# A change to a kernel

A Trainium2 kernel in raw Bass. Each change is traced through the code before it is run; then its result is given, and at the end why.

## The inputs

From the reference program:

~~~python
kernel_name = 'mk_gnn_preln_d4_gnn_r32_7301e0'
~~~

The reference program's inputs, by name, type and shape:

~~~text
x: float32 [3125, 128]
src: int32 [50000]
dst: int32 [50000]
edge_weight: float32 [50000]
L0_gnn_W: float32 [4, 128]
L0_gnn_a: float32 [4, 256]
L2_gnn_W1: float32 [8, 128, 64]
L2_gnn_a1: float32 [8, 128]
L2_gnn_W2: float32 [512, 128]
L2_gnn_a2: float32 [256]
L3_gnn_W1: float32 [128, 256]
L3_gnn_b1: float32 [256]
L3_gnn_g1: float32 [256]
L3_gnn_be1: float32 [256]
L3_gnn_W2: float32 [256, 256]
L3_gnn_b2: float32 [256]
L3_gnn_g2: float32 [256]
L3_gnn_be2: float32 [256]
L3_gnn_W3: float32 [256, 128]
L3_gnn_b3: float32 [128]
~~~

## The kernel

This version passes the check below. Parts that the changes do not touch are left out, as marked.

~~~python
from contextlib import ExitStack
import concourse.bass as bass
from concourse import mybir
F32 = mybir.dt.float32
F16 = mybir.dt.float16
BF16 = mybir.dt.bfloat16
I32 = mybir.dt.int32
ALU = mybir.AluOpType
ACT = mybir.ActivationFunctionType
AX = mybir.AxisListType
P = 128
N = 3125
D = 128
E = 50000
NB = -(-N // P)
# ... lines 16 to 24 left out
class Ctx:
    spent = []
    def __init__(self, nc, stack, stage):
        self.nc, self.stack, self.stage, self.sems = nc, stack, stage, []
# ... lines 29 to 31 left out
    def sb(self, name, shape, dt=F32):
        return self.stack.enter_context(self.nc.sbuf_tensor(f"{self.stage}_{name}", shape, dt))
# ... lines 34 to 36 left out
    def gather_sem(self, name):
        self.by_gather.append(self.sem(name))
# ... lines 39 to 41 left out
    def sem(self, name):
        self.sems.append(self.nc.alloc_semaphore(f"{self.stage}_{name}"))
        return self.sems[-1]
# ... lines 45 to 49 left out
    for sem in Ctx.spent:
        if sem in Ctx.by_gather:
# ... lines 52 to 54 left out
def prepare_edges(nc, src, dst, range_dram, K, h, gam, feat, sums, passed, rec_dram):
    with ExitStack() as stack:
# ... lines 57 to 73 left out
        v, rows_ready, turned, spread = c.sem("v"), c.sem("rows_ready"), c.sem("turned"), c.sem("spread")
        diag_ready, out_ready, stored, fetched = c.sem("diag_ready"), c.sem("out_ready"), c.sem("stored"), c.sem("fetched")
        kept, made = c.gather_sem("kept"), c.sem("made")
# ... lines 77 to 93 left out
        def _(pool):
# ... lines 95 to 101 left out
            for b in range(NB):
                pool.wait_ge(made, b // RECORD_GROUP + 1)
                pool.indirect_dma_start(rec_dram, bass.IndirectOffsetOnAxis(ap=K["order"][:, b:b + 1], axis=0),
                                        feat[:, b, 0, :], None).then_inc(kept, 16)
            pool.wait_ge(kept, 16 * NB)
        @block.vector
        def _(dve):
            done = [0]
            def step(ins):
                done[0] += 1
                ins.then_inc(v, 1)
                dve.wait_ge(v, done[0])
# ... lines 114 to 145 left out
            dve.wait_ge(spread, 1)
# ... lines 147 to 167 left out
        def _(pe):
# ... lines 169 to 178 left out
            last.then_inc(spread, 1)
# ... lines 180 to 189 left out
        self.eng, self.sem, self.n = eng, sem, 0
# ... lines 191 to 196 left out
        self.tile, self.sem, self.n = tile, sem, 0
# ... lines 198 to 203 left out
        self.eng, self.sem, self.n = eng, sem, 0
# ... lines 205 to 237 left out
def layer_norm(nc, K, h, stage, sums, passed, w, a_all, wa, w_dram, a_dram):
    with ExitStack() as stack:
        c = Ctx(nc, stack, stage)
        heads, _, F = w_dram.shape
        sq = c.sb("sq", [P, NB, D])
        product = c.sb("product", [P, heads, 2, F])
        mean, var, rstd = c.sb("mean", [P, NB]), c.sb("var", [P, NB]), c.sb("rstd", [P, NB])
# ... lines 245 to 249 left out
        def _(dve):
            step = Chain(dve, v)
            step(dve.tensor_reduce(mean[:, :], x[:, :, :], AX.X, ALU.add))
            step(dve.tensor_scalar(mean[:, :], mean[:, :], 1.0 / D, None, ALU.mult))
            step(dve.tensor_tensor(hd, x[:, :, :], mean[:, :].unsqueeze(2).to_broadcast([P, NB, D]), ALU.subtract))
            step(dve.tensor_tensor(sq[:, :, :], hd, hd, ALU.mult))
            step(dve.tensor_reduce(var[:, :], sq[:, :, :], AX.X, ALU.add))
            step(dve.tensor_scalar(var[:, :], var[:, :], 1.0 / D, 1e-5, ALU.mult, ALU.add))
# ... lines 258 to 272 left out
        def _(act):
# ... lines 274 to 276 left out
            act.activation(rstd[:, :], var[:, :], ACT.Sqrt).then_inc(a, 1)
HIGH_BITS = -4096
TANH_ONE = 7.99881172180175781
def halves(step, dve, a, high, low):
    step(dve.tensor_scalar(high.bitcast(I32), a.bitcast(I32), HIGH_BITS, None, ALU.bitwise_and))
    step(dve.tensor_tensor(low, a, high, ALU.subtract))
def product_error(step, dve, p, error, a2, b2, tmp):
    (ah, al), (bh, bl) = a2, b2
    step(dve.tensor_tensor(error, ah, bh, ALU.mult))
    step(dve.tensor_tensor(error, error, p, ALU.subtract))
# ... lines 287 to 289 left out
def add_product_once(step, dve, out, c, p, error, s, t, u):
    step(dve.tensor_tensor(s, p, c, ALU.add))
    step(dve.tensor_tensor(t, s, p, ALU.subtract))
    step(dve.tensor_tensor(u, s, t, ALU.subtract))
    step(dve.tensor_tensor(u, p, u, ALU.subtract))
    step(dve.tensor_tensor(t, c, t, ALU.subtract))
# ... lines 296 to 298 left out
class Division:
    GROUP = 5
    GROUPS = NB // GROUP
    def __init__(self, c, a, b, small, big):
        self.a, self.b = a, b
        self.inv, self.bh, self.bl = small
        self.q, self.qh, self.ql, self.m, self.high, self.low = big
# ... lines 306 to 309 left out
    def on_vector(self, step, dve):
# ... lines 311 to 313 left out
        def high_part(g):
# ... lines 315 to 317 left out
            for w in (bh, bl):
                step(dve.tensor_tensor(self.at(m, g), self.at(qh, g), wide(w, g), ALU.mult))
                step(dve.tensor_tensor(self.at(a, g), self.at(a, g), self.at(m, g), ALU.subtract))
        def low_part(g):
            for n, product in enumerate((self.high, self.low)):
                dve.wait_ge(self.lowered, 2 * g + n + 1)
                step(dve.tensor_tensor(self.at(a, g), self.at(a, g), self.at(product, g), ALU.subtract))
# ... lines 325 to 354 left out
def root_once(step, dve, root, v, cols):
    inv, rh, rl, e, m = (t[:, :] for t in cols)
    r, v = root[:, :], v[:, :]
    for last in (False, True):
# ... lines 359 to 362 left out
        step(dve.tensor_tensor(e, v, m, ALU.subtract))
        step(dve.scalar_tensor_tensor(m, rh, 2.0, rl, ALU.mult, ALU.mult))
        step(dve.tensor_tensor(e, e, m, ALU.subtract))
        step(dve.tensor_tensor(m, rl, rl, ALU.mult))
        step(dve.tensor_tensor(e, e, m, ALU.subtract))
        step(dve.scalar_tensor_tensor(m, e, 0.5, inv, ALU.mult, ALU.mult))
# ... lines 369 to 415 stand in the diff
            step(dve.tensor_scalar(h, h, 0.0, None, ALU.max))
        if beside is not None:
            @block.gpsimd
            def _(pool):
# ... lines 420 to 426 stand in the diff
    heads = w_col.shape[1]
    LANES, RING, STRIPS = 8, 4, 7
    with ExitStack() as stack:
        c = Ctx(nc, stack, "once")
# ... lines 431 to 444 left out
        acc, s, t, u = (c.sb(n, [P, 2, NB, LANES])[:, :, :, :] for n in ("acc", "s", "t", "u"))
# ... lines 446 to 449 left out
        ones, spread, record_made, numbered, parted = (c.sem(n) for n in ("ones", "spread", "record_made", "numbered", "parted"))
# ... lines 451 to 460 left out
        def _(pool):
            put_records(pool, K, table, PUT_BEFORE, ET, listed)
# ... lines 463 to 472 left out
            wait_landed(pool, listed, ET)
            pool.wait_ge(stored, 16 * NB)
        @block.tensor
        def _(pe):
# ... lines 477 to 493 left out
            for k in range(heads):
                last = pe.transpose(s_bank[0:PARTS3, k * P:(k + 1) * P], split[:, k, :, :].rearrange("p a b -> p (a b)"), ident16[:, :])
            last.then_inc(spread, 1)
# ... lines 497 to 540 left out
        def _(dve):
            step = Chain(dve, v)
            def errors(k):
                dve.wait_ge(scaled, k + 1)
                for half in range(2):
                    at = slice(half * HALF, (half + 1) * HALF)
                    step(dve.tensor_scalar(part.bitcast(I32), hh[:, at].bitcast(I32), HIGH_BITS, None, ALU.bitwise_and))
                    for side in range(2):
# ... lines 549 to 553 left out
                        step(dve.scalar_tensor_tensor(es, part, ah[:, k, side:side + 1], p_rows[:, k % 2, side, at], ALU.mult, ALU.subtract))
                        step(dve.scalar_tensor_tensor(es, part, al[:, k, side:side + 1], es, ALU.mult, ALU.add))
                    step(dve.tensor_tensor(part, hh[:, at], part, ALU.subtract))
# ... lines 557 to 562 left out
            def sums(k):
                dve.wait_ge(taken, STRIPS * (4 * k + 5))
                step(dve.tensor_copy(acc, p[:, :, :, 0:LANES]))
                for i in range(1, D // LANES):
                    at = slice(i * LANES, (i + 1) * LANES)
                    add_product_once(step, dve, acc, acc, p[:, :, :, at], e[:, :, :, at], s, t, u)
                dve.sem_inc(added, 1)
                for w in (4, 2, 1):
                    two = acc[:, :, :, 0:2 * w].rearrange("p s b (l t) -> p s b l t", t=2)
# ... lines 572 to 574 left out
                    if w > 1:
                        step(dve.tensor_copy(acc[:, :, :, 0:w], s[:, :, :, 0:w]))
# ... lines 577 to 592 left out
            for k in range(3):
                step(dve.tensor_copy(split[:, :, k, :], own[:, :, :]))
                if k < 2:
                    step(dve.tensor_tensor(own[:, :, :], own[:, :, :], split[:, :, k, :], ALU.subtract))
            dve.sem_inc(parted, 1)
            dve.memset(y_flat, 0.0)
# ... lines 599 to 605 stand in the diff
LOAD_ROWS = SLOT_ROWS // 4
GROUP_E = 8
GROUPS_E = 49
ROUND_MAGIC = 12582912.0
TOP_DEGREE = 4000.0
# ... lines 611 to 613 left out
PARTS3 = 3 * NB
def read_edges(nc, src, dst, weight, low_dram, K):
    with ExitStack() as stack:
        c = Ctx(nc, stack, "lists")
        src_i, dst_i = c.sb("src_i", [P, 4, P], I32), c.sb("dst_i", [P, 4, P], I32)
# ... lines 619 to 623 left out
        saved, spread = c.sem("saved"), c.sem("spread")
# ... lines 625 to 634 left out
        def _(sp):
# ... lines 636 to 643 left out
            for k in range(4):
                at = slice(k * 98 * P, (k + 1) * 98 * P)
                sp.dma_start(K["low_wide"][:, at], broadcast(low_dram[at])).then_inc(spread, 16)
            sp.wait_ge(spread, 64)
# ... lines 648 to 671 left out
def count_before(nc, K):
# ... lines 673 to 675 left out
    with ExitStack() as stack:
        c = Ctx(nc, stack, "count")
        hot = c.sb("hot", [P, RING, GROUP_E, P], F16)
        iota_i = c.sb("iota_i", [P, P], I32)
        iota_h = c.sb("iota_h", [P, P], F16)
        iota_p_i = c.sb("iota_p_i", [P, 1], I32)
# ... lines 682 to 734 left out
def order_nodes(nc, K, row_dram):
    ON_DVE = 12
    with ExitStack() as stack:
        c = Ctx(nc, stack, "order")
        node, node_i = c.sb("node", [P, NB]), c.sb("node_i", [P, NB], I32)
# ... lines 740 to 744 left out
        iota_i, iota_b, iota_l = c.sb("iota_i", [P, P], I32), c.sb("iota_b", [P, NB]), c.sb("iota_l", [P, P])
# ... lines 746 to 761 left out
        turned, saved, spread, spread_heard = c.sem("turned"), c.sem("saved"), c.sem("spread"), c.sem("spread_heard")
        gathered, based = c.sem("gathered"), c.sem("based")
        degree = K["carry"][:, GROUPS_E, :]
        marks = {}
# ... lines 766 to 781 left out
        def split_count(step, dve, out_r, out_k, a):
            step(dve.tensor_scalar(out_k, a, 1.0 / 2048, ROUND_MAGIC, ALU.mult, ALU.add))
            step(dve.tensor_scalar(out_k, out_k, -ROUND_MAGIC, 2048.0, ALU.add, ALU.mult))
            step(dve.tensor_tensor(out_r, a, out_k, ALU.subtract))
        @block.vector
        def _(dve):
# ... lines 788 to 793 left out
            step(dve.tensor_tensor(key[:, :], key[:, :], node[:, :], ALU.subtract))
            step(dve.tensor_scalar(low_key[:, :], key[:, :], -1.0, None, ALU.mult))
            marks["key"] = step.n
# ... lines 797 to 803 left out
            marks["turned"] = step.n
            dve.wait_ge(spread, 16)
# ... lines 806 to 820 left out
            marks["hot"] = step.n
            dve.wait_ge(gathered, 1)
            step(dve.tensor_copy(deg_s[:, :], p_valued[:, 2 * NB:3 * NB]))
            step(dve.tensor_tensor(deg_s[:, :], deg_s[:, :], p_valued[:, 3 * NB:4 * NB], ALU.add))
            marks["deg_s"] = step.n
# ... lines 826 to 833 left out
            marks["most"] = step.n
            dve.wait_ge(based, 1)
            step(dve.tensor_copy(base_row[:, :], p_base[:, 0:NB + 1]))
            step(dve.tensor_copy(K["ends"][:, :], p_ends[0:PARTS3, 0:2]))
# ... lines 838 to 841 left out
            step(dve.tensor_copy(K["passes"][:, :], total[:, :]))
# ... lines 843 to 848 left out
            step(dve.tensor_tensor(K["before"][:, :, 0:GROUP_E, :], K["before"][:, :, 0:GROUP_E, :],
                                   full.unsqueeze(2).to_broadcast([P, GROUPS_E, GROUP_E, NB]), ALU.add))
        @block.tensor
        def _(pe):
            pe.wait_ge(v, marks["key"])
            pe.transpose(p_turn[0:NB, 0:P], key[:, :], K["ident"][:, :]).then_inc(turned, 1)
            pe.wait_ge(v, marks["hot"])
# ... lines 856 to 858 left out
            last.then_inc(gathered, 1)
            pe.wait_ge(v, marks["deg_s"])
            pe.transpose(p_turn[0:NB, P:2 * P], deg_s[:, :], K["ident"][:, :]).then_inc(turned, 1)
            pe.wait_ge(shaped, 3)
            pe.wait_ge(v, marks["most"])
            clear(pe, K, p_base, NB + 1)
            clear(pe, K, p_ends, 2)
            for k in range(2):
                add_product(pe, p_base[:, 0:NB + 1], most_wide[:, k, :], below[:, :])
                add_product(pe, p_ends[0:PARTS3, 0:1], below3[:, :, :].rearrange("p a c -> p (a c)"), most_two[:, k:k + 1])
                last = add_product(pe, p_ends[0:PARTS3, 1:2], upto3[:, :, :].rearrange("p a c -> p (a c)"), most_two[:, k:k + 1])
            last.then_inc(based, 1)
        @block.sync
        def _(sp):
            sp.wait_ge(v, marks["turned"])
            sp.dma_start(row_dram.rearrange("(b p) -> b p", p=P), turned_sb[:, :]).then_inc(saved, 16)
            sp.wait_ge(saved, 16)
            sp.dma_start(key_row[:, :], broadcast(row_dram)).then_inc(spread, 16)
            sp.wait_ge(spread, 16)
# ... lines 878 to 884 left out
def wait_landed(eng, landed, count):
    for k in range(IN_FLIGHT):
        eng.wait_ge(landed[k], 16 * ((count - k + IN_FLIGHT - 1) // IN_FLIGHT))
def put_records(pool, K, table, first, end, listed):
    for t in range(first, end):
        lanes = min(P, E - t * P)
        pool.indirect_dma_start(table, bass.IndirectOffsetOnAxis(ap=K["place"][0:lanes, t:t + 1], axis=0),
                                K["record"][0:lanes, t, :], None).then_inc(listed[t % IN_FLIGHT], 16)
        K["spacing"].keep(pool)
def blank_table(nc, K, table):
    n_passes = nc.values_load(K["passes"][0:1, 0:1], min_val=1, max_val=MOST_PASSES)
    with nc.Fori(0, n_passes) as turn:
        with ExitStack() as stack:
            blanked = Ctx(nc, stack, "blank").sem("blanked")
            with nc.Block() as block:
                @block.sync
                def _(sp):
                    blank = K["zero"].bitcast(I32)[0:LOAD_ROWS, 0:2 * P]
                    sp.dma_start(slot_rows(table, turn), blank.unsqueeze(1).to_broadcast([LOAD_ROWS, 4, 2 * P])).then_inc(blanked, 16)
                    sp.wait_ge(blanked, 16)
# ... lines 905 to 910 stand in the diff
        ident16 = c.sb("ident16", [P, P], F16)
# ... lines 912 to 917 stand in the diff
        zeroed, gathered = c.sem("zeroed"), c.lanes("gathered")
        x = K["x"]
        block = stack.enter_context(nc.Block())
        tiles = GROUPS_E * GROUP_E
        def low_of(t):
            return K["low_wide"][:, t * P:(t + 1) * P]
        @block.gpsimd
        def _(pool):
# ... lines 926 to 931 left out
            for b in range(NB):
                pool.indirect_dma_start(x[:, b, :], None, x_dram, bass.IndirectOffsetOnAxis(ap=K["order"][:, b:b + 1], axis=0),
                                        bounds_check=N - 1, oob_is_err=False).then_inc(gathered[b % IN_FLIGHT], 16)
                K["spacing"].keep(pool)
            wait_landed(pool, gathered, NB)
        @block.vector
# ... lines 938 to 944 stand in the diff
                step(dve.tensor_tensor(picked[:, g % 2, :, :, :], view, hot, ALU.mult))
                dve.sem_inc(taken, 1)
# ... lines 947 to 952 stand in the diff
                if q >= EQUAL:
                    pe.wait_ge(masked, q - EQUAL + 1)
                bank = p_equal[q % EQUAL]
                pe.matmul(bank[:, :], ident16[:, :], earlier[:, :, :].rearrange("p a b -> p (a b)"), start=True, stop=True)
# ... lines 957 to 1017 left out
def ball_points(nc, K, feat, h, gam):
    with ExitStack() as stack:
        c = Ctx(nc, stack, "ball")
        big = [c.sb(f"big{k}", [P, NB, D])[:, :, :] for k in range(6)]
        acc = c.sb("acc", [P, NB, 16])
        norm, th, s2 = c.sb("norm", [P, NB]), c.sb("th", [P, NB]), c.sb("s2", [P, NB])
        cols = [c.sb(f"col{k}", [P, NB]) for k in range(5)]
        v, a = c.sem("v"), c.sem("a")
        marks = []
        division = Division(c, h[:, :, :], norm, cols[0:3], big)
        block = stack.enter_context(nc.Block())
        def wide(t):
            return t[:, :].unsqueeze(2).to_broadcast([P, NB, D])
        @block.vector
        def _(dve):
            step = Chain(dve, v)
            step(dve.tensor_tensor(big[0], h[:, :, :], h[:, :, :], ALU.mult))
            sum_by_windows(step, dve, big[0], acc, s2)
            marks.append(step.n)
            dve.wait_ge(a, 1)
            root_once(step, dve, norm, s2, cols)
            step(dve.tensor_scalar(norm[:, :], norm[:, :], 1e-15, None, ALU.max))
            step(dve.tensor_scalar(cols[0][:, :], norm[:, :], 20.0, None, ALU.min))
            marks.append(step.n)
            dve.wait_ge(a, 3)
            near, e, m = cols[0][:, :], cols[1][:, :], cols[2][:, :]
            step(dve.tensor_scalar(e, e, 1.0, None, ALU.add))
            step(dve.reciprocal(e, e))
            step(dve.tensor_scalar(e, e, -2.0, 1.0, ALU.mult, ALU.add))
            step(dve.tensor_tensor(e, e, th[:, :], ALU.subtract))
            step(dve.scalar_tensor_tensor(m, near, 1.0, e, ALU.is_ge, ALU.mult))
            step(dve.tensor_tensor(th[:, :], th[:, :], m, ALU.add))
            step(dve.scalar_tensor_tensor(th[:, :], norm[:, :], TANH_ONE, th[:, :], ALU.is_ge, ALU.max))
            step(dve.tensor_tensor(h[:, :, :], h[:, :, :], wide(th), ALU.mult))
            division.on_vector(step, dve)
            step(dve.tensor_tensor(big[0], h[:, :, :], h[:, :, :], ALU.mult))
            sum_by_lanes(step, dve, big[0], acc, s2)
            step(dve.tensor_scalar(s2[:, :], s2[:, :], -1.0, 1.0, ALU.mult, ALU.add))
            step(dve.tensor_scalar(s2[:, :], s2[:, :], 1e-15, None, ALU.max))
            step(dve.reciprocal(gam[:, :], s2[:, :]))
            step(dve.tensor_scalar(gam[:, :], gam[:, :], 2.0, None, ALU.mult))
            step(dve.tensor_scalar(feat[:, :, 0, D], gam[:, :], -1.0, None, ALU.add))
        @block.scalar
        def _(act):
            act.wait_ge(v, marks[0])
            act.activation(norm[:, :], s2[:, :], ACT.Sqrt).then_inc(a, 1)
            act.wait_ge(v, marks[1])
            act.activation(th[:, :], norm[:, :], ACT.Tanh).then_inc(a, 1)
            act.activation(cols[1][:, :], cols[0][:, :], ACT.Exp, scale=2.0).then_inc(a, 1)
            division.on_scalar(act)
def blend_and_count(nc, c, table, rec_dram, ct_dram, K, passed, sums, turn):
    PART, PARTS_KEPT, LAG = 8, 13, 3
# ... lines 1070 to 1075 left out
    raw, row_f = c.sb("raw", [LOAD_ROWS, 4, 2 * P], I32), c.sb("row_f", [LOAD_ROWS, 2, 4, P])
    live, weight = c.sb("live", [P, SLOT_ROWS]), c.sb("weight", [P, SLOT_ROWS])
    here, ends = c.sb("here", [PARTS3, SLOT_ROWS], BF16), c.sb("ends", [PARTS3, SLOT_ROWS])
    slot, when_i = c.sb("slot", [P, SLOT_ROWS], I32), c.sb("when_i", [P, SLOT_ROWS], I32)
    when, chunk_row = c.sb("when", [P, SLOT_ROWS]), c.sb("chunk_row", [1, SLOT_ROWS], I32)
# ... lines 1081 to 1085 left out
    gathered = [c.gather_sem(f"gathered{k}") for k in range(PARTS_KEPT)]
# ... lines 1087 to 1100 left out
    with nc.Block() as block:
        @block.gpsimd
        def _(pool):
            pool.iota(when_i[:, :], [[1, SLOT_ROWS]], base=0, channel_multiplier=0).then_inc(counting, 1)
            pool.wait_ge(ready, 1)
            for t in range(SLOT_ROWS):
# ... lines 1107 to 1109 left out
                pool.indirect_dma_start(got[:, t % KEPT, :], None, rec_dram,
                                        bass.IndirectOffsetOnAxis(ap=slot[:, t:t + 1], axis=0)).then_inc(gathered[part % PARTS_KEPT], 16)
# ... lines 1112 to 1114 left out
        def _(dve):
# ... lines 1116 to 1118 left out
            step(dve.tensor_scalar(ends[:, :], when[0:PARTS3, :], K["ends"][:, 1:2], None, ALU.is_lt))
            step(dve.scalar_tensor_tensor(here[:, :], when[0:PARTS3, :], K["ends"][:, 0:1], ends[:, :], ALU.is_ge, ALU.mult))
# ... lines 1121 to 1135 left out
            def add_row(t):
                part = t // PART
                if t % PART == 0:
                    dve.wait_ge(gathered[part % PARTS_KEPT], 16 * PART * (part // PARTS_KEPT + 1))
# ... lines 1140 to 1179 left out
        def _(pe):
# ... lines 1181 to 1184 left out
            pe.matmul(p_reach[:, 0:SLOT_ROWS], K["reach_rows"][:, :], here[:, :], start=True, stop=True)
# ... lines 1186 to 1211 left out
        def _(sp):
            sp.dma_start(raw[:, :, :], slot_rows(table, turn)).then_inc(loaded, 16)
# ... lines 1214 to 1218 left out
def add_midpoints(nc, K, sums):
    top = 1.0 - 1e-7
    with ExitStack() as stack:
# ... lines 1222 to 1230 left out
        def _(dve):
            step = Chain(dve, v)
            den, sign, n2, norm, u, w, t, inv, lg = (cols[n][:, :] for n in cols)
# ... lines 1234 to 1274 left out
        def _(act):
            n2, norm, u, t, lg = (cols[n][:, :] for n in ("n2", "norm", "u", "t", "lg"))
# ... lines 1277 to 1397 left out
def sum_neighbours(nc, c, table, rec_dram, K, s_rows, passed, y, turn):
    PART, HELD = 8, 8
# ... lines 1400 to 1424 left out
    gathered = [c.gather_sem(f"gathered{k}") for k in range(HELD)]
    when, here = got[:, HELD * PART - 1, 0:SLOT_ROWS], got[0:PARTS3, HELD * PART - 2, :].bitcast(BF16)[:, 0:SLOT_ROWS]
    when_i, counting = slot, c.sem("counting")
    def wait_gathered(eng, part):
        eng.wait_ge(gathered[part % HELD], (part // HELD + 1) * 16 * PART)
    def rows_of(part):
        return slice(part % HELD * PART, (part % HELD + 1) * PART)
    with nc.Block() as block:
        @block.sync
        def _(sp):
            sp.dma_start(raw[:, :, :], slot_rows(table, turn)).then_inc(loaded, 16)
        @block.gpsimd
        def _(pool):
            pool.iota(when_i[:, :], [[1, SLOT_ROWS]], base=0, channel_multiplier=0).then_inc(counting, 1)
            pool.wait_ge(ready, 1)
            for part in range(first_part[SETS]):
                if part == HELD - 1:
                    pool.wait_ge(turned, 3)
                for t in range(part * PART, (part + 1) * PART):
                    if t >= HELD * PART:
                        pool.wait_ge(added, t - HELD * PART + 1)
                    pool.indirect_dma_start(got[:, t % (HELD * PART), :], None, rec_dram,
                                            bass.IndirectOffsetOnAxis(ap=slot[:, t:t + 1], axis=0)).then_inc(gathered[part % HELD], 16)
# ... lines 1448 to 1451 left out
        def _(pe):
# ... lines 1453 to 1457 left out
            pe.matmul(p_reach[:, 0:SLOT_ROWS], K["reach_rows"][:, :], here, start=True, stop=True).then_inc(turned, 1)
# ... lines 1459 to 1537 left out
def finish_once(nc, K, y):
    heads = 4
    with ExitStack() as stack:
# ... lines 1541 to 1556 left out
        def _(dve):
# ... lines 1558 to 1563 left out
            def subtract_high(k):
                for part in (bh, bl):
                    step(dve.tensor_tensor(m, qh, wide(part, k), ALU.mult))
                    step(dve.tensor_tensor(head(k), head(k), m, ALU.subtract))
            def subtract_low(k):
                for n, product in enumerate((low_high, low_low)):
                    dve.wait_ge(products, 2 * k + n + 1)
                    step(dve.tensor_tensor(head(k), head(k), product, ALU.subtract))
# ... lines 1572 to 1659 left out
def first_layer(nc, K, table, listed, rec_dram, w_dram, a_dram):
    heads = w_dram.shape[0]
    with ExitStack() as stack:
        c = Ctx(nc, stack, "first")
        passed = c.sb("passed", [P, 1])
        s_rows = c.sb("s_rows", [PARTS3, heads, P], BF16)
        y = c.sb("y", [P, NB, heads, D + 1])
        with ExitStack() as inner:
            ci = Ctx(nc, inner, "scored")
# ... lines 1669 to 1675 stand in the diff
                def _(sp):
                    sp.dma_start(w_all[:, :, 0:D], broadcast(w_dram)).then_inc(kept, 16)
                    sp.dma_start(w_col[:, :], w_dram.rearrange("h f -> f h"), allow_slow_non_contiguous=True).then_inc(kept, 16)
                    sp.dma_start(a_col[:, :, :], a_dram.rearrange("h (t f) -> f h t", t=2), allow_slow_non_contiguous=True).then_inc(kept, 16)
                    sp.wait_ge(kept, 48)
            scores_once(nc, K, h, w_all, w_col, a_col, s_col, d_col, s_rows, y, passed, table, listed, rec_dram)
        end_layer(nc)
        n_passes = nc.values_load(K["passes"][0:1, 0:1], min_val=1, max_val=MOST_PASSES)
        with nc.Fori(0, n_passes) as turn:
            with ExitStack() as s:
                sum_neighbours(nc, Ctx(nc, s, "sum"), table, rec_dram, K, s_rows, passed, y, turn)
            end_pass(nc)
        finish_once(nc, K, y)
def sort_edges(nc, K, stack, src, dst, weight, low_dram, row_dram, x_dram, table, listed):
    tiles = GROUPS_E * GROUP_E
# ... lines 1691 to 1697 stand in the diff
        K.update(hi=ci.sb("hi", [P, 4 * P], F16), low=ci.sb("low", [P, 4 * P], F16), low_wide=ci.sb("low_wide", [P, tiles * P], F16),
                 block=ci.sb("block", [P, tiles, NB], F16), iota_p=ci.sb("iota_p", [P, 1]),
                 carry=ci.sb("carry", [P, GROUPS_E + 1, NB]), before=ci.sb("before", [P, GROUPS_E, GROUP_E + 1, NB], F16),
                 home=ci.sb("home", [P, GROUPS_E, 2, NB], F16))
# ... lines 1702 to 1705 left out
        blank_table(nc, K, table)
        place_edges(nc, K, x_dram)
    spread_parts(nc, K, "reach", K["reach"][:, :].unsqueeze(1), K["reach_rows"][:, :].unsqueeze(1))
    number_chunks(nc, K)
def project_heads(nc, K, h, w, wa, rows, s_col, s_rows, rec_dram, h_dram):
    _, heads, F = w.shape
    WIDTH = heads * (F + 1)
    with ExitStack() as stack:
# ... lines 1714 to 1722 left out
        parted, spread = c.sem("parted"), c.sem("spread")
        v, ones, kept, stored = c.sem("v"), c.sem("ones"), c.sem("kept"), c.gather_sem("stored")
        block = stack.enter_context(nc.Block())
        @block.sync
        def _(sp):
            sp.dma_start(h_dram.rearrange("(b p) f -> p b f", p=P), h[:, :, :]).then_inc(kept, 16)
            sp.wait_ge(kept, 16)
# ... lines 1730 to 1741 left out
        def _(pe):
# ... lines 1743 to 1758 left out
            for k in range(heads):
                last = pe.transpose(spread_bank[0:PARTS3, k * P:(k + 1) * P], split[:, k, :, :].rearrange("p a b -> p (a b)"), ident16[:, :])
            last.then_inc(spread, 1)
# ... lines 1762 to 1775 left out
        def _(dve):
# ... lines 1777 to 1784 left out
            for k in range(3):
                step(dve.tensor_copy(split[:, :, k, :], own[:, :, :]))
                if k < 2:
                    step(dve.tensor_tensor(own[:, :, :], own[:, :, :], split[:, :, k, :], ALU.subtract))
            dve.sem_inc(parted, 1)
            dve.wait_ge(spread, 1)
            step(dve.tensor_copy(s_rows[:, :, :], spread_bank[0:PARTS3, 0:heads * P].rearrange("q (k l) -> q k l", l=P)))
def attend_rows(nc, c, table, rec_dram, ct_dram, cs_dram, K, s_rows, passed, own, y, turn):
    heads, F1 = y.shape[2], y.shape[3]
    WIDTH = heads * F1
    BUFS, ROWS = 3, 13
# ... lines 1796 to 1799 left out
    live, slot = c.sb("live", [P, SLOT_ROWS]), c.sb("slot", [P, SLOT_ROWS], I32)
    here, ends = c.sb("here", [PARTS3, SLOT_ROWS], BF16), live[0:PARTS3, :]
    when, when_i = c.sb("when", [P, SLOT_ROWS]), slot
    chunk_wide, chunk_ids = c.sb("chunk_wide", [1, SLOT_ROWS]), c.sb("chunk_ids", [1, SLOT_ROWS // IDS], I32)
    got = c.sb("got", [P, BUFS, ROWS, WIDTH + heads])
    spare = got[0:LOAD_ROWS, BUFS - 1, :, :].rearrange("p r f -> p (r f)")
    raw = spare.bitcast(I32)[:, 0:8 * P].rearrange("p (q x) -> p q x", q=4)
# ... lines 1807 to 1819 left out
    spread, kept, leaked, exped, factors = (c.sem(n) for n in ("spread", "kept", "leaked", "exped", "factors"))
    scaled, weighed, added = c.sem("scaled"), c.sem("weighed"), c.sem("added")
    gathered = [c.gather_sem(f"gathered{k}") for k in range(BUFS)]
    with nc.Block() as block:
        @block.sync
        def _(sp):
            sp.dma_start(raw[:, :, :], slot_rows(table, turn)).then_inc(loaded, 16)
# ... lines 1827 to 1841 left out
        def _(pool):
            pool.iota(when_i[:, :], [[1, SLOT_ROWS]], base=0, channel_multiplier=0).then_inc(counting, 1)
            pool.wait_ge(ready, 1)
            for n in range(SETS):
                buf = n % BUFS
                for r in range(ROWS):
# ... lines 1848 to 1850 left out
                    pool.indirect_dma_start(got[:, buf, r, :], None, rec_dram,
                                            bass.IndirectOffsetOnAxis(ap=slot[:, t:t + 1], axis=0)).then_inc(gathered[buf], 16)
        @block.tensor
        def _(pe):
# ... lines 1855 to 1857 left out
            pe.matmul(p_reach[:, 0:SLOT_ROWS], K["reach_rows"][:, :], here[:, :], start=True, stop=True).then_inc(turned, 1)
            pe.matmul(p_chunk[0:1, 0:SLOT_ROWS], K["number"][:, :], here[:, :], start=True, stop=True).then_inc(turned, 1)
            for h in range(heads):
                if h >= 4:
                    pe.wait_ge(kept, h - 3)
                pe.matmul(p_own[h % 4][:, 0:SLOT_ROWS], s_rows[:, h, :], here[:, :], start=True, stop=True).then_inc(spread, 1)
# ... lines 1864 to 1871 left out
            pe.wait_ge(kept, heads)
# ... lines 1873 to 1889 left out
        def _(dve):
# ... lines 1891 to 1908 left out
            dve.wait_ge(kept, heads)
            regs = [dve.alloc_register(f"row_of{k}") for k in range(ID_REGS)]
            one_id = dve.alloc_register("one_id")
            def leak(n):
                buf, at = n % BUFS, slice(n * ROWS, (n + 1) * ROWS)
                dve.wait_ge(gathered[buf], (n // BUFS + 1) * 16 * ROWS)
# ... lines 1915 to 1956 left out
            step(dve.tensor_copy(K["out_deg"][:, :], degrees[:, 0:NB]))
# ... lines 1958 to 1960 left out
        def _(act):
            act.preload_act_table(ACT.Exp)
            for h in range(heads):
                act.wait_ge(spread, h + 1)
                act.copy(own[:, h, :], p_own[h % 4][:, 0:SLOT_ROWS]).then_inc(kept, 1)
# ... lines 1966 to 2096 left out
def attend_last(nc, K, h_dram, back_dram, row3_dram, ct_dram):
# ... lines 2098 to 2100 left out
    with ExitStack() as stack:
# ... lines 2102 to 2107 left out
        acc = [[c.ps(f"acc{s}{b}") for b in range(3)] for s in range(2)]
# ... lines 2109 to 2111 left out
        v, spread, by_act, by_dve, factors = (c.sem(n) for n in ("v", "spread", "by_act", "by_dve", "factors"))
# ... lines 2113 to 2141 left out
        def _(pe):
            pe.wait_ge(returned, 16)
            for m, at, w in strips():
# ... lines 2145 to 2149 left out
                last.then_inc(spread, 1)
# ... lines 2151 to 2166 left out
        def _(act):
# ... lines 2168 to 2172 left out
            for m, at, w in strips():
                if m % 2 == 0:
                    act.wait_ge(spread, m + 1)
# ... lines 2176 to 2200 left out
        def _(dve):
            step = Chain(dve, v)
            step(dve.tensor_scalar(none[:, :], K["out_deg"][:, :], 0.5, None, ALU.is_lt))
            dve.wait_ge(returned, 16)
            step(dve.tensor_scalar(bias[:, :], d_col, -1.0, None, ALU.mult))
            for m, at, w in strips():
                if m % 2 == 1:
                    dve.wait_ge(spread, m + 1)
# ... lines 2209 to 2211 left out
            def mean(i):
# ... lines 2213 to 2249 left out
    heads, _, F = w1_dram.shape
# ... lines 2251 to 2292 left out
def fourth_layer(nc, K, ct_dram, cs_dram, row_dram, p_dram, out_dram):
    RING = 10
    TAIL = N - (NB - 1) * P
    with ExitStack() as stack:
# ... lines 2297 to 2305 left out
        mean, var, root = c.sb("mean", [P, NB]), c.sb("var", [P, NB]), c.sb("root", [P, NB])
# ... lines 2307 to 2311 left out
        stats, moments = c.sb("stats", [P, 4, 7, 6]), c.sb("moments", [P, 4, 2])
# ... lines 2313 to 2321 left out
        v, rooted, weights, saved, spread = (c.sem(n) for n in ("v", "rooted", "weights", "saved", "spread"))
# ... lines 2323 to 2339 left out
        def _(sp):
# ... lines 2341 to 2354 left out
            sp.dma_start(inv_row[:, :], broadcast(row_dram)).then_inc(spread, 16)
# ... lines 2356 to 2475 left out
        def _(act):
# ... lines 2477 to 2492 left out
            def take_root(k):
                act.wait_ge(measured, k + 1)
                act.activation(rstd[:, k:k + 1], moments[:, k, 1:2], ACT.Sqrt).then_inc(rooted, 1)
            for g in range(STRIPS):
                at, n = strip_blocks(g)
                act.wait_ge(squared, g + 1)
                act.activation(root[:, at:at + n], var[:, at:at + n], ACT.Sqrt).then_inc(rooted, 1)
# ... lines 2500 to 2531 left out
        def _(dve):
# ... lines 2533 to 2535 left out
            def low_part(s, g):
# ... lines 2537 to 2539 left out
                step(dve.tensor_tensor(z2[s % 2][:, at:at + count, 1, :], whole[:, n % 2, 0:count * P].rearrange("p (b f) -> p b f", f=P),
                                       z2[s % 2][:, at:at + count, 0, :], ALU.subtract))
                dve.sem_inc(split, 1)
            def take_turns(turns):
                for i, (s, g) in enumerate(turns):
# ... lines 2545 to 2550 left out
                    else:
                        step(dve.tensor_tensor(out.rearrange("p (b f) -> p b f", f=P), turn_bank[:, 0:count * P].rearrange("p (b f) -> p b f", f=P),
                                               wide_of(K["inv_in"][:, at:at + count], count), ALU.mult))
# ... lines 2554 to 2567 left out
            def measure(use, rows, k):
# ... lines 2569 to 2571 left out
                step(dve.bn_aggr(moments[:, k, :], stats[:, k, :, :].rearrange("p a b -> p (a b)")))
                step(dve.tensor_scalar(moments[:, k, 1:2], moments[:, k, 1:2], 1e-5, None, ALU.add))
# ... lines 2574 to 2577 left out
            def normalise(o):
                measure(f"hidden{o}", two[o], o)
                invert_root(o)
                for m, at, w in strips():
                    step(dve.tensor_scalar(two[o][:, at:at + w], two[o][:, at:at + w], moments[:, o, 0:1], rstd[:, o:o + 1], ALU.subtract, ALU.mult))
# ... lines 2583 to 2586 left out
            inverse_degree(step, dve, inv, K["out_deg"])
# ... lines 2588 to 2591 left out
            for g in range(STRIPS):
                at, n = strip_blocks(g)
                xg, hg, sg = x[:, at:at + n, :], h[:, 0:n, :], sq[:, 0:n, :]
                step(dve.tensor_reduce(mean[:, at:at + n], xg, AX.X, ALU.add))
                step(dve.tensor_scalar(mean[:, at:at + n], mean[:, at:at + n], 1.0 / D, None, ALU.mult))
                step(dve.tensor_tensor(hg, xg, wide_of(mean[:, at:at + n], n), ALU.subtract))
                step(dve.tensor_tensor(sg, hg, hg, ALU.mult))
                step(dve.tensor_reduce(var[:, at:at + n], sg, AX.X, ALU.add))
                step(dve.tensor_scalar(var[:, at:at + n], var[:, at:at + n], 1.0 / D, 1e-5, ALU.mult, ALU.add))
                dve.sem_inc(squared, 1)
                dve.wait_ge(rooted, g + 1)
                step(dve.reciprocal(root[:, at:at + n], root[:, at:at + n]))
                step(dve.tensor_tensor(hg, hg, wide_of(root[:, at:at + n], n), ALU.mult))
                step(dve.tensor_scalar(hg, hg, 0.0, None, ALU.max))
                step(dve.tensor_scalar(z2[0][:, at:at + n, 0, :], hg, SPLIT, None, ALU.mult))
                step(dve.scalar_tensor_tensor(z2[0][:, at:at + n, 1, :], hg, SPLIT, z2[0][:, at:at + n, 0, :], ALU.mult, ALU.subtract))
# ... lines 2608 to 2610 left out
            dve.wait_ge(spread, 16)
# ... lines 2612 to 2636 left out
            for o in range(2):
                invert_root(2 + o)
                step(dve.tensor_tensor(gain[:, o:o + 1], rstd[:, 2 + o:3 + o], g2[:, o:o + 1], ALU.mult))
                step(dve.tensor_tensor(offset[:, o:o + 1], moments[:, 2 + o, 0:1], gain[:, o:o + 1], ALU.mult))
                step(dve.tensor_tensor(offset[:, o:o + 1], be2[:, o:o + 1], offset[:, o:o + 1], ALU.subtract))
# ... lines 2642 to 2673 left out
def gnn_kernel(nc, x, src, dst, edge_weight, l0_w, l0_a, l2_w1, l2_a1, l2_w2, l2_a2, w1, b1, g1, be1, w2, b2, g2, be2, w3, b3, out):
    def scratch(name, size, dt):
        return nc.dram_tensor(name, [size], dt).ap()
    ct, cs = scratch("ct", NP * NP, F16), scratch("cs", NP * NP, F16)
    inv_row = scratch("inv_row", NP, F32)
    ranges = scratch("ranges", 512, I32)
    rec = nc.dram_tensor("rec", [NP, RECORD], F32).ap()
    rec1 = nc.dram_tensor("rec1", [NP, D + 1], F32).ap()
    table = nc.dram_tensor("table", [MOST_PASSES * SLOTS, 2], I32).ap()
    h2 = nc.dram_tensor("h2", [NP, D], F32).ap()
    back = nc.dram_tensor("back", [NP, 2 * D], F32).ap()
    row3 = nc.dram_tensor("row3", [NP, D + 3], F32).ap()
    rec2 = nc.dram_tensor("rec2", [NP, 8 * (D // 2 + 1) + 8], F32).ap()
    low, key = scratch("low", 4 * P * P, F16), scratch("key", NP, F32)
    with ExitStack() as stack:
        c = Ctx(nc, stack, "kept")
        K = {"x": c.sb("x", [P, NB, D]), "pad": c.sb("pad", [P, NB]), "zero": c.sb("zero", [P, 512], BF16),
             "ident": c.sb("ident", [P, P]), "out_deg": c.sb("out_deg", [P, NB]), "inv_in": c.sb("inv_in", [P, NB])}
        load_nodes(nc, K, x)
        with ExitStack() as inner:
            kept = Ctx(nc, inner, "table")
            listed = kept.lanes("listed")
            K["spacing"] = Spacing(kept.sb("pause", [P, 4])[:, :], kept.sem("paused"))
            sort_edges(nc, K, inner, src, dst, edge_weight, low, key, x, table, listed)
            end_layer(nc)
            first_layer(nc, K, table, listed, rec, l0_w, l0_a)
            second_layer(nc, K, src, dst, ranges, table, rec1, ct)
            end_layer(nc)
            third_layer(nc, K, table, rec2, h2, back, row3, ct, cs, l2_w1, l2_a1, l2_w2, l2_a2)
# ... lines 2703 to 2708 left out
def kernel(**inputs):
# ... lines 2710 to 2714 left out
    for name in _INS:
# ... lines 2716 to 2719 left out
        args.append(nc.dram_tensor(f"in_{name}_dram", a.shape, mybir.dt.from_np(a.dtype), kind="ExternalInput").ap())
    args.append(nc.dram_tensor("out_0_dram", (N, D), F32, kind="ExternalOutput").ap())
# ... lines 2722 to 2724 left out
~~~

## The check

Each version is built for the chip and then run in the instruction-level simulator with its race detector on. The run must end, and the outputs must be finite and agree with the reference within bounds. A version can fail by a data race, a semaphore race, a deadlock, NaN or inf, wrong values, a read of memory that it has not written, or a refusal by the build. The simulator fills memory that was never written with NaN and refuses most reads of bytes that still belong to an earlier tile. The race detector takes semaphore waits and drains, with what follows from them, as order. Queue order serves between TensorE's matmuls and transposes, except in the row-tile case below; on another engine it does not order a compute instruction's write after an earlier compute instruction's read, whatever the distance. It also counts as data races, when nothing orders them, two engines on one PSUM bank and 32-partition quadrant, reads included; two matmuls from different row tiles of one tiling mode into one bank and quadrant; and two Pool instructions in which different Q7 cores both read or both write the same 16 partitions, the cores being counted from each operand's start partition. A wait on an engine's compute instruction covers its earlier compute instructions. Most reads of SBUF or PSUM bytes last written under another tensor's name are refused, padding included.

## Change 1, to the kernel above

~~~diff
--- before.py
+++ after.py
@@ -369,47 +369,67 @@
         step(dve.tensor_tensor(r, r, m, ALU.add))
 def sum_by_lanes(step, dve, a, acc, out):
     step(dve.tensor_tensor(acc[:, :, :], a[:, :, 0:16], a[:, :, 16:32], ALU.add))
+    yield
     for k in range(2, 8):
         step(dve.tensor_tensor(acc[:, :, :], acc[:, :, :], a[:, :, 16 * k:16 * k + 16], ALU.add))
+        yield
     for w in (8, 4):
         four = acc[:, :, 0:2 * w].rearrange("p b (u t l) -> p b u t l", t=2, l=4)
         for u in range(w // 4):
             step(dve.tensor_tensor(acc[:, :, 4 * u:4 * u + 4], four[:, :, u, 0, :], four[:, :, u, 1, :], ALU.add))
+            yield
     step(dve.tensor_tensor(acc[:, :, 0:1], acc[:, :, 0:1], acc[:, :, 1:2], ALU.add))
+    yield
     step(dve.tensor_tensor(acc[:, :, 2:3], acc[:, :, 2:3], acc[:, :, 3:4], ALU.add))
+    yield
     step(dve.tensor_tensor(out[:, :].unsqueeze(2), acc[:, :, 0:1], acc[:, :, 2:3], ALU.add))
+    yield
 def sum_by_windows(step, dve, a, acc, out):
     win = a.rearrange("p b (w s) -> p b w s", s=32)
     four = acc[:, :, 0:4]
     step(dve.tensor_tensor(four, win[:, :, :, 0], win[:, :, :, 1], ALU.add))
+    yield
     for s in range(2, 32):
         step(dve.tensor_tensor(four, four, win[:, :, :, s], ALU.add))
+        yield
     o = out[:, :].unsqueeze(2)
     step(dve.tensor_tensor(o, acc[:, :, 0:1], acc[:, :, 1:2], ALU.add))
+    yield
     for w in (2, 3):
         step(dve.tensor_tensor(o, o, acc[:, :, w:w + 1], ALU.add))
-def layer_norm_once(nc, K, h, stage, beside=None):
+        yield
+def centre_and_square(step, dve, x, mean, var, h, squares, acc):
+    for _ in sum_by_lanes(step, dve, x, acc, mean):
+        yield
+    step(dve.tensor_scalar(mean[:, :], mean[:, :], 1.0 / D, None, ALU.mult))
+    step(dve.tensor_tensor(h, x, mean[:, :].unsqueeze(2).to_broadcast([P, NB, D]), ALU.subtract))
+    yield
+    step(dve.tensor_tensor(squares, h, h, ALU.mult))
+    yield
+    for _ in sum_by_windows(step, dve, squares, acc, var):
+        yield
+    step(dve.tensor_scalar(var[:, :], var[:, :], 1.0 / D, 1e-5, ALU.mult, ALU.add))
+def layer_norm_once(nc, K, h, stage, beside=None, moments=None):
     with ExitStack() as stack:
         c = Ctx(nc, stack, stage)
         big = [c.sb(f"big{k}", [P, NB, D])[:, :, :] for k in range(6)]
         acc = c.sb("acc", [P, NB, 16])
-        mean, var, root = c.sb("mean", [P, NB]), c.sb("var", [P, NB]), c.sb("root", [P, NB])
+        mean, var = moments or (c.sb("mean", [P, NB]), c.sb("var", [P, NB]))
+        root = c.sb("root", [P, NB])
         cols = [c.sb(f"col{k}", [P, NB]) for k in range(5)]
-        v, a = c.sem("v"), c.sem("a")
+        v, a, spread = c.sem("v"), c.sem("a"), c.sem("spread")
         x = K["x"]
-        marks = []
         division = Division(c, h, root, cols[0:3], big)
         block = stack.enter_context(nc.Block())
         @block.vector
         def _(dve):
             step = Chain(dve, v)
-            sum_by_lanes(step, dve, x[:, :, :], acc, mean)
-            step(dve.tensor_scalar(mean[:, :], mean[:, :], 1.0 / D, None, ALU.mult))
-            step(dve.tensor_tensor(h, x[:, :, :], mean[:, :].unsqueeze(2).to_broadcast([P, NB, D]), ALU.subtract))
-            step(dve.tensor_tensor(big[0], h, h, ALU.mult))
-            sum_by_windows(step, dve, big[0], acc, var)
-            step(dve.tensor_scalar(var[:, :], var[:, :], 1.0 / D, 1e-5, ALU.mult, ALU.add))
-            marks.append(step.n)
+            if moments is None:
+                for _ in centre_and_square(step, dve, x[:, :, :], mean, var, h, big[0], acc):
+                    pass
+                dve.sem_inc(spread, 1)
+            else:
+                step(dve.tensor_tensor(h, x[:, :, :], mean[:, :].unsqueeze(2).to_broadcast([P, NB, D]), ALU.subtract))
             dve.wait_ge(a, 1)
             root_once(step, dve, root, var, cols)
             division.on_vector(step, dve)
@@ -420,7 +440,8 @@
                 beside(pool)
         @block.scalar
         def _(act):
-            act.wait_ge(v, marks[0])
+            if moments is None:
+                act.wait_ge(spread, 1)
             act.activation(root[:, :], var[:, :], ACT.Sqrt).then_inc(a, 1)
             division.on_scalar(act)
 def scores_once(nc, K, h, w_all, w_col, a_col, s_col, d_col, s_rows, y, passed, table, listed, rec_dram):
@@ -599,7 +620,7 @@
             dve.wait_ge(spread, 1)
             step(dve.tensor_copy(s_rows[:, :, :], s_bank[0:PARTS3, 0:heads * P].rearrange("q (k l) -> q k l", l=P)))
 IN_FLIGHT = 4
-PUT_BEFORE = 66
+PUT_BEFORE = 50
 SLOT_ROWS = 416
 SLOTS = SLOT_ROWS * P
 MOST_PASSES = -(-(E + ET) // SLOT_ROWS)
@@ -905,6 +926,7 @@
         end_pass(nc)
 def place_edges(nc, K, x_dram):
     EQUAL, FOUND = 3, 3
+    FIRST_NORM, NORM_STEPS = 23, 2
     with ExitStack() as stack:
         c = Ctx(nc, stack, "place")
         earlier = c.sb("earlier", [P, 4, P], F16)
@@ -912,6 +934,7 @@
         same = c.sb("same", [P, EQUAL, 4, P], F16)
         picked = c.sb("picked", [P, 2, GROUP_E, 2, NB])
         place = c.sb("place", [P, 2, GROUP_E, 2])
+        centred, squares, acc = c.sb("centred", [P, NB, D]), c.sb("squares", [P, NB, D]), c.sb("acc", [P, NB, 16])
         p_equal = [c.ps(f"p_equal{k}") for k in range(EQUAL)]
         p_found = [c.ps(f"p_found{k}") for k in range(FOUND)]
         begun, v, equal, masked, found, taken = (c.sem(n) for n in ("begun", "v", "equal", "masked", "found", "taken"))
@@ -938,7 +961,14 @@
         def _(dve):
             step = Chain(dve, v)
             step(dve.tensor_copy(ident16[:, :], K["ident"][:, :]))
+            mean, var = K["moments"]
+            norm = centre_and_square(step, dve, x[:, :, :], mean, var, centred[:, :, :], squares[:, :, :], acc)
             for g in range(GROUPS_E):
+                if g == FIRST_NORM:
+                    wait_landed(dve, gathered, NB)
+                if g >= FIRST_NORM:
+                    for _ in range(NORM_STEPS):
+                        next(norm, None)
                 dve.wait_ge(found, g + 1)
                 hot = K["block"][:, g * GROUP_E:(g + 1) * GROUP_E, :].unsqueeze(2).to_broadcast([P, GROUP_E, 2, NB])
                 view = p_found[g % FOUND][:, 0:GROUP_E * 2 * NB].rearrange("p (t a b) -> p t a b", a=2, b=NB)
@@ -947,6 +977,8 @@
                 step(dve.tensor_reduce(place[:, g % 2, :, :], picked[:, g % 2, :, :, :], AX.X, ALU.add))
                 step(dve.scalar_tensor_tensor(K["place"][:, g * GROUP_E:(g + 1) * GROUP_E], place[:, g % 2, :, 0], float(P),
                                               place[:, g % 2, :, 1], ALU.mult, ALU.add))
+            for _ in norm:
+                pass
         @block.tensor
         def _(pe):
             def compare(q):
@@ -1669,7 +1701,7 @@
             s_col, d_col = ci.sb("s_col", [P, heads, NB]), ci.sb("d_col", [P, heads, NB])
             h = ci.sb("h", [P, NB, D])[:, :, :]
             w_all, w_col, a_col = ci.sb("w_all", [P, heads, D + 1]), ci.sb("w_col", [P, heads]), ci.sb("a_col", [P, heads, 2])
-            layer_norm_once(nc, K, h, "norm0", beside=lambda pool: put_records(pool, K, table, 0, PUT_BEFORE, listed))
+            layer_norm_once(nc, K, h, "norm0", lambda pool: put_records(pool, K, table, 0, PUT_BEFORE, listed), K["moments"])
             kept = ci.sem("kept")
             with nc.Block() as block:
                 @block.sync
@@ -1691,7 +1723,7 @@
     kept = Ctx(nc, stack, "edges")
     K.update(record=kept.sb("record", [P, 4 * P, 2], I32), place=kept.sb("place", [P, tiles], I32),
              order=kept.sb("order", [P, NB], I32), reach=kept.sb("reach", [P, NB]), ends=kept.sb("ends", [PARTS3, 2]),
-             passes=kept.sb("passes", [1, 1], I32), reach_rows=kept.sb("reach_rows", [PARTS3, P], BF16),
+             moments=(kept.sb("mean", [P, NB]), kept.sb("var", [P, NB])), passes=kept.sb("passes", [1, 1], I32), reach_rows=kept.sb("reach_rows", [PARTS3, P], BF16),
              number=kept.sb("number", [PARTS3, 1], BF16))
     with ExitStack() as inner:
         ci = Ctx(nc, inner, "sort")
~~~

### Trace

1. The hunks, in order.
- `sum_by_lanes` and `sum_by_windows` gain `yield` after each step. `centre_and_square` is new. `layer_norm_once` gains `moments` and the semaphore `spread`, and loses `marks`.
- ACT in `layer_norm_once` waits on `spread` only if `moments is None`.
- `PUT_BEFORE` goes from 66 to 50.
- `place_edges` gains `FIRST_NORM, NORM_STEPS = 23, 2` and the tensors `centred`, `squares` and `acc`. Its DVE loop interleaves the norm and drains the rest after the loop.
- `first_layer` passes `beside` and `K["moments"]` positionally.
- `sort_edges` adds `moments=(mean, var)` to the kept tensors, each [P, 25] F32.

2. Space in `place_edges`, in bytes per partition.
- Kept: x 12800, pad 100, zero 1024, ident 512, out_deg 100, inv_in 100, together 14636. The pause tile adds 16.
- Edges: record 4096, place 1568, order 100, reach 100, ends 8, moments 200, passes 4, reach_rows 256, number 2, together 6334.
- Sort: hi 1024, low 1024, low_wide 392·128·2 = 100352, block 19600, iota_p 4, carry 5000, before 22050, home 4900, together 153954.
- Place: earlier 1024, ident16 256, same 3072, picked 3200, place 128, centred 12800, squares 12800, acc 1600, together 34880.
- The total is 209820. The Trainium skill's SBUF page gives about 208 KiB usable. That leaves about 3,000 bytes, more than small alignment padding on some thirty tensors would take. The printed allocations fit.

3. Does the interleaved norm read `x` before the gather lands? At g = 23 the DVE runs `wait_landed(dve, gathered, NB)`. With NB = 25 and four lanes, lane 0 has (25+3)//4 = 7 transfers, so it waits for 112. Lanes 1, 2 and 3 have 6 each and wait for 96. Those are the full counts, so every DMA has landed. The first `next(norm, None)` comes after the waits. The generator was created earlier, but its body does not run at creation. This closes on the wait line.

4. Does the norm finish, and in order? `sum_by_lanes` yields 1 + 6 + 3 + 3 = 13 times. Then there is one yield after the mean scaling and subtraction, and one after the squares. `sum_by_windows` yields 1 + 30 + 1 + 2 = 34 times. That makes 49 yields. Groups 23 to 48 give 26·2 = 52 `next` calls, and the 50th runs the final `tensor_scalar` on `var`. Further calls return None, and `for _ in norm` finds nothing left. Each operation goes through `step`, the chain on `v`, so `acc` is reused by windows only after lanes has finished with it.

5. Do the extra steps on `v` stall another engine? The PE wait printed in `place_edges` uses `masked`, not `v`. The other waits are in left-out lines. The extra increments only raise `v` later in the program, from g = 23 on, and `dve.sem_inc(taken, 1)` still comes once per group. Nothing printed shows a wait that could be met too early.

6. `layer_norm_once` with moments: ACT reads `var` with no wait inside the block. `var` was written in the block of `place_edges`, and blocks and an `end_layer` stand between (`spread_parts`, `number_chunks` and `end_layer(nc)` follow `place_edges`). DVE writes `h` from `x` and `mean`, then `dve.wait_ge(a, 1)` guards `root`. ACT's first instruction raises `a`. No cycle appears.

7. The case `moments is None`: the generator is drained by `for _ in centre_and_square(...)`, then `dve.sem_inc(spread, 1)`. `Chain` has already waited for the last step, as the printed `step` in `prepare_edges` does with `dve.wait_ge(v, done[0])`; the body of `Chain` is left out. ACT waits for spread 1. This holds up.

8. `PUT_BEFORE = 50`: `put_records(..., 0, 50)` runs in the norm and `put_records(pool, K, table, PUT_BEFORE, ET, listed)` runs in `scores_once`. Together they still cover every t once, on `listed[t % IN_FLIGHT]`, so `wait_landed(pool, listed, ET)` keeps its counts.

9. A generator function does nothing when merely called. Are all callers of the two sums adapted? `ball_points` has no hunk, and it still has `sum_by_windows(step, dve, big[0], acc, s2)` and `sum_by_lanes(step, dve, big[0], acc, s2)` as bare statements. Python builds a generator object for each and drops it. None of the `step(...)` calls inside run, so no instruction is emitted for either sum.

10. The effect in `ball_points`, instruction by instruction. The first DVE step writes `big[0] = h*h`, so `step.n` is 1. The sum emits nothing, and `marks.append(step.n)` stores 1. ACT does `act.wait_ge(v, marks[0])`, which is met after the square, then `act.activation(norm[:, :], s2[:, :], ACT.Sqrt)`. `s2` comes from `c.sb("s2", [P, NB])` inside this function's own stack. Its only intended writer before that point was `sum_by_windows`. The later writers, the `tensor_scalar` operations on `s2`, come after `division` and read `s2` themselves.

11. What do those bytes hold? Either nothing ever wrote them, which the simulator fills with NaN, or an earlier stage's tensor used that address under another name, and such a read is refused. With the large `sort` and first-layer tensors released before, reuse is likely. Both are a read of memory that `s2` never wrote. The wait itself is met, so no hang comes first, and the build has no operand to reject: an unwritten tensor is a legal operand.

12. Is `ball_points` reached? Its call site is in left-out lines. Its parameters `feat, h, gam` match those of `prepare_edges(nc, src, dst, range_dram, K, h, gam, feat, ...)`, and `second_layer` is called in `gnn_kernel` with `src, dst, ranges`. It writes `feat` and `gam`, so it is very probably live in the second layer.

13. Ranking: the norm in `place_edges`, the moments path and the split of the puts close on their waits and counts. The certain fault, given that `ball_points` is called, is the Sqrt of unwritten `s2`, the same on every schedule. The forecast is a refused read of unwritten or another tensor's bytes; NaN in an output is the less likely form.

Verdict before the run: it reads memory that it has not written, or goes out of bounds (chance of passing: 3 in 100).

### Result

The version read memory that it had not written, or went out of bounds.

~~~text
RuntimeError: Attempt to read data for sbuf tensor ball_s2 (id: 173) accessed memory that's potentially conflicting with
  - norm1_col0 (line 33, 
~~~

## Trying a fix

Steps 9 to 11 found this fault. The message's `ball_s2` is the `s2` of `ball_points`, and `norm1_col0` is likely a column of an earlier `layer_norm_once`. Both bare calls there, to `sum_by_windows` and `sum_by_lanes`, must be drained so that their steps are emitted.

~~~diff
--- before.py
+++ after.py
@@ -1065,5 +1065,6 @@
             step = Chain(dve, v)
             step(dve.tensor_tensor(big[0], h[:, :, :], h[:, :, :], ALU.mult))
-            sum_by_windows(step, dve, big[0], acc, s2)
+            for _ in sum_by_windows(step, dve, big[0], acc, s2):
+                pass
             marks.append(step.n)
             dve.wait_ge(a, 1)
@@ -1084,5 +1085,6 @@
             division.on_vector(step, dve)
             step(dve.tensor_tensor(big[0], h[:, :, :], h[:, :, :], ALU.mult))
-            sum_by_lanes(step, dve, big[0], acc, s2)
+            for _ in sum_by_lanes(step, dve, big[0], acc, s2):
+                pass
             step(dve.tensor_scalar(s2[:, :], s2[:, :], -1.0, 1.0, ALU.mult, ALU.add))
             step(dve.tensor_scalar(s2[:, :], s2[:, :], 1e-15, None, ALU.max))
~~~

Draining both generators restores the instructions of `ball_points` in their old order, so `marks[0]` again counts the last write of `s2` before the Sqrt. No tensor or semaphore is added. The remaining risks are faults later than the first message, or a caller of either sum in a left-out line. The simulator passed through `place_edges` and the first norm before it stopped, but value errors there would show only at the end. Chance of passing: 88 in 100.

The patched version passed the check.

The run confirms that draining both generators cures the fault; the message was about `s2`, and the loop over `sum_by_lanes` was not tested alone. No order beyond the old steps of `ball_points` is added, and no part of the change is given up. The printed code shows no third bare call. That `norm1_col0` comes from `layer_norm_once` rests on left-out lines and was marked likely. The patched version was not run on a chip.

## Why change 1 failed

The deciding rule is Python's: calling a function that holds a `yield` builds a generator, and its body runs only when it is iterated. That a read of bytes under another name is refused comes from the check's statement. Before the change both sums were plain functions, so the bare calls emitted their steps.

A chip would be harmed too (not run): `ball_points` emits neither sum, so the norm would come from leftover bytes.

The trace in hindsight. The forecast was right, and by the real cause: step 9 decided it, and steps 10 and 11 carried it to the refused read. The recounts hold: 209820 bytes, 49 yields against 52 `next` calls, waits of 112 and 96. The failing result settles step 11's choice in favour of another tensor's bytes, and step 12's doubt whether `ball_points` is reached. The passing run of the patched version bears out steps 3 to 8 together, though none alone. Step 12 rested on a call site left out, steps 5 and 7 on left-out waits and on the body of `Chain`, and the padding remark in step 2 is a guess.

To carry over. When a helper that emits instructions gains a `yield`, check that every caller iterates it to its end, those without a hunk in the diff included; a bare call emits nothing and leaves its output tensor as it was, here unwritten.
